# A change to a kernel

A Trainium2 kernel in raw Bass for eight cores. Each change is traced through the code before it is run; then its result is given, and at the end why.

## The inputs

The reference program's inputs, by name, type and shape, before any split over the cores:

~~~text
x: float32 [32, 128, 128]
ctx_1024: float32 [32, 128, 128]
mask_BxSxS2_ik1: int32 [32, 128, 128]
L0_attn_phazor_init_re: float32 [128]
L0_attn_phazor_init_im: float32 [128]
L0_attn_phazor_angle: float32 [128]
L0_attn_ln_minus_ln_phazor_abs: float32 [128]
L0_attn_last_conv_re: float32 [128]
L0_attn_last_conv_im: float32 [128]
L0_attn_ln_phazor_scale: float32 [128]
L0_xattn_Wq: float32 [128, 128]
L0_xattn_bq: float32 [128]
L0_xattn_Wk: float32 [128, 128]
L0_xattn_bk: float32 [128]
L0_xattn_Wv: float32 [128, 128]
L0_xattn_bv: float32 [128]
L0_xattn_Wo: float32 [128, 128]
L0_xattn_bo: float32 [128]
L0_ffn_w_gate: float32 [352, 128]
L0_ffn_w_up: float32 [352, 128]
L0_ffn_w_down: float32 [128, 352]
~~~

## The kernel

This version passes the check below. Parts that the changes do not touch are left out, as marked.

~~~python
from contextlib import ExitStack
import numpy as np
import concourse.bass as bass
from concourse import mybir
F32 = mybir.dt.float32
BF16 = mybir.dt.bfloat16
I32 = mybir.dt.int32
ALU = mybir.AluOpType
ACT = mybir.ActivationFunctionType
AX_X = mybir.AxisListType.X
CORES = 8
P = 128
BATCH = 32
B = BATCH // CORES
S = 128
D = 128
H = 16
DK = D // H
G = 4
NG = H // G
F = 352
NT = -(-F // P)
FT = [(c, min(P, F - c)) for c in range(0, F, P)]
WCOLS = 2 * NT * P + F
BLOCK = 16
NX, NB, NW = D // BLOCK, F // BLOCK, WCOLS // BLOCK
EPS = 1e-5
SCALE = DK ** -0.5
MASKED = -float(2 ** 60)
TINY_SCALE = 1e-12
TIE_DOWN = 1.0 + 2.0 ** -22
MAGIC_UNIT = 2.0 ** 22
LEAST_MAGIC = MAGIC_UNIT * (1.0 + 2.0 ** -7)
TWO_PI = 6.283185307179586
TURN = 6.283185
ROUND = 1.5 * 2.0 ** 23
Q_PARTS = (0, 0, 0, 1, 1, 2)
K_PARTS = (0, 1, 2, 0, 1, 0)
PAIRS = len(Q_PARTS)
Q_GATHERS = ((0, 1), (1, 2), (2, B))
HL = H // 2
TILE = P // 2
MROWS = 2
STEPS = S + 1
PAR = 7
EARLY = PAR + STEPS + P
LATE = 4 * D + 3 + D + H
def build_decoder(nc, x, early, late, ctx, mask, wf, out):
    with ExitStack() as stack:
        def sb(name, shape, dt=F32):
            return stack.enter_context(nc.sbuf_tensor(name, shape, dt))
        def each(name, shape, dt=F32):
            return [sb(f"{name}{b}", shape, dt) for b in range(B)]
        def sem(name):
            return stack.enter_context(nc.semaphore(name))
        bank = [stack.enter_context(nc.psum_tensor(f"bank{i}", [P, 512], F32)) for i in range(8)]
        X = sb("X", [P, B, D])
        EARLY_SB = sb("EARLY_SB", [P, EARLY])
        LATE_SB = sb("LATE_SB", [P, LATE])
        CTXT = sb("CTXT", [P, B * S])
        MI = sb("MI", [P, B * S], I32)
        WF = sb("WF", [P, WCOLS])
        par = EARLY_SB[:, 0:PAR]
        steps = EARLY_SB[:, PAR:PAR + STEPS]
        IF = EARLY_SB[:, PAR + STEPS:EARLY]
        WT = LATE_SB[:, 0:4 * D].rearrange("p (j d) -> p j d", j=4)
        bv = LATE_SB[:, 4 * D + 2:4 * D + 3]
        BO = LATE_SB[:, 4 * D + 3:5 * D + 3]
        heads = LATE_SB[:, 5 * D + 3:LATE]
        IB = sb("IB", [P, P], BF16)
        minus_IB = sb("minus_IB", [P, P], BF16)
        SEL = sb("SEL", [MROWS * H, H], BF16)
# ... lines 73 to 80 left out
        GC = sb("GC", [P, 4])
        AB = sb("AB", [P, 2, S])
        ab_tmp = sb("ab_tmp", [P, 2, S])
        DECAY = sb("DECAY", [P, 2, S])
        carry_tmp = sb("carry_tmp", [P, S])
        carry_sum = sb("carry_sum", [P, S])
        carry = sb("carry", [P, S])
        ST1, ST2, ST3 = (each(f"ST{i}_", [P, 6]) for i in (1, 2, 3))
        MV1, MV2, MV3 = (each(f"MV{i}_", [P, 2]) for i in (1, 2, 3))
        VE1, VE2, VE3 = (each(f"VE{i}_", [P, 1]) for i in (1, 2, 3))
        RS1, RS2, RS3 = (each(f"RS{i}_", [P, 1]) for i in (1, 2, 3))
        XN1 = each("XN1_", [P, D])
        U = each("U", [P, 2, S])
        W = each("W", [P, 2, S])
        M = each("M", [P, 2, S])
        X1 = each("X1_", [P, D])
        X1B = each("X1B", [P, D])
        XN2 = each("XN2_", [P, D])
        XT = each("XT", [P, S])
        QPARTS = sb("QPARTS", [P, 3, B * S], BF16)
        KPARTS = sb("KPARTS", [P, 3, B * S], BF16)
        QS = sb("QS", [P, HL, B * S], BF16)
        KS = sb("KS", [P, HL, B * S], BF16)
        BQK = sb("BQK", [P, 2])
        VZ = sb("VZ", [P, B, H, 32])
        MB = sb("MB", [P, B * S], BF16)
        NM = each("NM", [P, H])
        MS = each("MS", [P, MROWS, H], BF16)
        MT = each("MT", [MROWS * H, S], BF16)
        PT = [[[sb(f"PT{i}_{r}{e}", [P, G * S]) for e in range(2)] for r in range(2)] for i in range(2)]
        OT = each("OT", [P, 2 * S])
        RZ = each("RZ", [P, H])
        ON = each("ON", [P, D])
        ONT = each("ONT", [P, S])
        X2 = each("X2_", [P, D])
        XN3 = each("XN3_", [P, D])
        XQ = each("XQ", [P, D])
        XQT = each("XQT", [P, S])
        SG = each("SG", [P, F])
        HH = each("HH", [P, F])
        HQ = each("HQ", [P, F])
        HQT = each("HQT", [P, NT, S])
        OUT = each("OUT", [P, D])
        WFQ = sb("WFQ", [P, WCOLS])
        WGU = sb("WGU", [P, 2, F])
        WD = sb("WD", [P, NT, D])
        class Fp4:
# ... lines 128 to 141 left out
        pool_const, filler_ready = sem("pool_const"), sem("filler_ready")
        vz_clear, vz_ones = sem("vz_clear"), sem("vz_ones")
        ib_ready, sel_ready = sem("ib_ready"), sem("sel_ready")
        turn_steps, decay_steps, forward_steps, carry_steps = (
            sem(f"{n}_steps") for n in ("turn", "decay", "forward", "carry"))
        gate_steps, ni_ready = sem("gate_steps"), sem("ni_ready")
        warmed = sem("warmed")
        act_table = sem("act_table")
        ab_ready, carry_ready = sem("ab_ready"), sem("carry_ready")
        stat1, mv1, ve1, rs1, xn1_ready = (sem(n) for n in ("stat1", "mv1", "ve1", "rs1", "xn1_ready"))
        stat2, mv2, ve2, rs2, xn2_ready = (sem(n) for n in ("stat2", "mv2", "ve2", "rs2", "xn2_ready"))
        stat3, mv3, ve3, rs3, xn3_ready = (sem(n) for n in ("stat3", "mv3", "ve3", "rs3", "xn3_ready"))
        xn1T_done, u_ready, w_ready, m_ready = (sem(n) for n in ("xn1T_done", "u_ready", "w_ready", "m_ready"))
        x1_done, x1_ready, x1b_ready = sem("x1_done"), sem("x1_ready"), sem("x1b_ready")
        xT_done, xt_ready = sem("xT_done"), sem("xt_ready")
        k_done, v_done, q_done = sem("k_done"), sem("v_done"), sem("q_done")
        kp1_ready, kp2_ready, kp3_ready = (sem(f"k{n}_ready") for n in ("p1", "p2", "p3"))
        qp1_ready, qp2_ready, qp3_ready = (sem(f"q{n}_ready") for n in ("p1", "p2", "p3"))
        k_less, q_less = sem("k_less"), sem("q_less")
        v_ready = sem("v_ready")
        mb_ready = sem("mb_ready")
        ks_in = sem("ks_in")
        ks_clear, qs_clear = sem("ks_clear"), sem("qs_clear")
        bias_done, bias_ready = sem("bias_done"), sem("bias_ready")
        qs_in = [sem(f"qs_in{n}") for n in range(len(Q_GATHERS))]
        qs_in_pool = sem("qs_in_pool")
        s_done, max_done, m1_ready, m2_ready = (sem(n) for n in ("s_done", "max_done", "m1_ready", "m2_ready"))
        mT_done, mt_ready = sem("mT_done"), sem("mt_ready")
        st_done, exp_done, pv_done, ot_ready, oT_done = (
            sem(n) for n in ("st_done", "exp_done", "pv_done", "ot_ready", "oT_done"))
        rz_ready, on_ready, onT_done, ont_ready = (sem(n) for n in ("rz_ready", "on_ready", "onT_done", "ont_ready"))
        x2_done, x2_ready = sem("x2_done"), sem("x2_ready")
        w_max, w_nudged, w_scale, w_inv, w_norm, w_abs, w_magic, w_sum, w_grid, wfq_ready = (
            sem(f"w_{n}") for n in ("max", "nudged", "scale", "inv", "norm", "abs", "magic", "sum", "grid", "q_ready"))
        wT_done, wgu_ready, wd_ready = sem("wT_done"), sem("wgu_ready"), sem("wd_ready")
        x_stage = [sem(f"x_stage{b}") for b in range(B)]
        h_stage = [sem(f"h_stage{b}") for b in range(B)]
        xq_ready, hq_ready = ([sem(f"{n}q_ready{b}") for b in range(B)] for n in "xh")
        xqT_done, xqt_ready = sem("xqT_done"), sem("xqt_ready")
        gu_done, sg_ready, hh_ready = sem("gu_done"), sem("sg_ready"), sem("hh_ready")
        hT_done, hqt_ready = sem("hT_done"), sem("hqt_ready")
        down_done, out_ready = sem("down_done"), sem("out_ready")
        out_stored = sem("out_stored")
        k_ps, v_ps = bank[0][:], bank[1][:]
        q_ps, bias_ps = bank[4][:, 0:S], bank[4][:, S:S + 2]
        xn1T_ps, x1_ps, xT_ps = bank[5][:, 0:S], bank[6][:, 0:D], bank[7][:, 0:S]
        mT_ps = bank[6][0:MROWS * H, 384:384 + S // 2].bitcast(BF16)
        pv_ps, oT_ps = bank[4][:, 0:2 * S], bank[4][:, 2 * S:4 * S]
        onT_ps, x2_ps = bank[4][:, 0:S], bank[4][:, S:2 * S]
        gate_ps, xqT_ps = bank[5][:, 0:F], bank[5][:, F:F + S]
        up_ps = bank[6][:, 0:F]
        hT_ps, down_ps = bank[7][:, 0:NT * S], bank[7][:, NT * S:NT * S + D]
        def row(b):
            return slice(b * S, (b + 1) * S)
        bq, bk = BQK[:, 0:1], BQK[:, 1:2]
        def half(e):
            return slice(e * TILE, (e + 1) * TILE)
        def blocks(a):
            return a.rearrange("p (n e) -> p n e", e=BLOCK)
        def spread(a, n):
            return a.unsqueeze(2).broadcast_to([P, n, BLOCK])
        block = stack.enter_context(nc.Block())
        @block.sync
        def _(sp):
            def load(dst, src, arrived):
                sp.dma_start(dst, src).then_inc(arrived, 16)
            def gather_k(c):
                part = K_PARTS[c]
                sp.wait_ge(ks_clear, 1)
                sp.wait_ge((kp1_ready, kp2_ready, kp3_ready)[part], 1)
                sp.dma_start(KS[c:P:DK, :, :], KPARTS[:, part, :]).then_inc(ks_in, 16)
            def gather_q(n, c):
                part, (first, end) = Q_PARTS[c], Q_GATHERS[n]
                cols = slice(first * S, end * S)
                sp.wait_ge(qs_clear, 1)
                sp.wait_ge((qp1_ready, qp2_ready, qp3_ready)[part], end)
                sp.dma_start(QS[c:P:DK, :, cols], QPARTS[:, part, cols]).then_inc(qs_in[n], 16)
            def store(b):
                sp.wait_ge(out_ready, b + 1)
                sp.dma_start(out[b], OUT[b][:]).then_inc(out_stored, 16)
# ... lines 222 to 256 left out
        def _(pool):
# ... lines 258 to 260 left out
            def power(ve, rs, done, rs_done, b):
                pool.wait_ge(done, b + 1)
                pool.tensor_tensor(rs[b][:], ve[b][:], neg_half[:], ALU.pow).then_inc(rs_done, 1)
            def mask_bias(b):
                pool.wait_ge(mask_in, 16)
                pool.tensor_scalar(MB[:, row(b)], MI[:, row(b)], 0.0, MASKED, ALU.is_equal, ALU.mult)\
                    .then_inc(mb_ready, 1)
            def carry_decay():
                pool.wait_ge(carry_steps, 2)
                pool.tensor_tensor(carry[:], carry_sum[:], mag[:], ALU.mult).then_inc(carry_ready, 1)
            def bias_o(b):
                pool.wait_ge(x1_ready, b + 1)
                pool.wait_ge(late_in, 16)
                pool.tensor_tensor(X1B[b][:], X1[b][:], BO, ALU.add).then_inc(x1b_ready, 1)
            def clear_v(n):
                pool.memset(VZ[:, 2 * n:2 * n + 2], 0.0).then_inc(vz_clear, 1)
            def ones_v():
                pool.wait_ge(vz_clear, 2)
                for e in range(2):
                    pool.memset(VZ[:].rearrange("p b (r e) c -> p (b r) e c", e=2)
                                [:, :, e, 16 + DK * e:16 + DK * (e + 1)], 1.0).then_inc(vz_ones, 1)
            def clear_q():
                pool.memset(QS[:].bitcast(F32), 0.0).then_inc(qs_clear, 1)
            def gather_q0(c):
                part = Q_PARTS[c]
                pool.wait_ge(qs_clear, 1)
                pool.wait_ge((qp1_ready, qp2_ready, qp3_ready)[part], 1)
                pool.dma_start(QS[c:P:DK, :, row(0)], QPARTS[:, part, row(0)]).then_inc(qs_in_pool, 16)
            def power1(b):
                power(VE1, RS1, ve1, rs1, b)
            def power2(b):
                power(VE2, RS2, ve2, rs2, b)
            def power3(b):
                power(VE3, RS3, ve3, rs3, b)
# ... lines 295 to 315 left out
            def divide(q, stage, src):
                pool.wait_ge(stage, 4)
                pool.tensor_tensor(blocks(q.norm[:]), blocks(src[:]), spread(q.inv[:], q.n), ALU.mult)\
                    .then_inc(stage, 1)
            def rescale(q, stage, dst, dst_ready):
                pool.wait_ge(stage, 8)
                pool.tensor_tensor(blocks(dst[:]), blocks(q.grid[:]), spread(q.minus_scale[:], q.n), ALU.mult)\
                    .then_inc(dst_ready, 1)
            def divide_x(b):
                divide(q_x[b], x_stage[b], XN3[b])
            def rescale_x(b):
                rescale(q_x[b], x_stage[b], XQ[b], xq_ready[b])
            def divide_h(b):
                divide(q_h[b], h_stage[b], HH[b])
            def rescale_h(b):
                rescale(q_h[b], h_stage[b], HQ[b], hq_ready[b])
            pool.wait_ge(pool_const, 2)
            clear_q()
            clear_v(0)
            clear_v(1)
            power1(0)
            power1(1)
            carry_decay()
            power1(2)
            ones_v()
            power2(0)
            power1(3)
            mask_bias(0)
            power2(1)
            gather_q0(2)
            gather_q0(4)
            mask_bias(1)
            power2(2)
            mask_bias(2)
            mask_bias(3)
            power2(3)
            bias_o(0)
            bias_o(1)
            bias_o(2)
            bias_o(3)
            weights(0, 0)
            weights(1, 0)
            weights(0, 1)
            weights(2, 0)
            weights(1, 1)
            weights(0, 2)
            weights(1, 2)
            weights(0, 3)
            weights(2, 1)
            weights(1, 3)
            weights(2, 2)
            weights(2, 3)
            power3(0)
            power3(1)
            power3(2)
# ... lines 371 to 378 left out
        def _(act):
            def preload():
                act.wait_ge(pool_const, 2)
                act.activation(warm[:, 1:2], warm[:, 0:1], ACT.Exp).then_inc(warmed, 1)
            def decay():
                act.wait_ge(early_in, 16)
                act.activation(col[:, 0:1], par[:, 5:6], ACT.Exp).then_inc(act_table, 1)
            def decay_powers():
                act.wait_ge(decay_steps, 1)
                act.activation(col[:, 2:3], col[:, 1:2], ACT.Exp).then_inc(act_table, 1)
                act.activation(mag[:], steps[:, 1:STEPS], ACT.Exp, scale=col[:, 1:2]).then_inc(act_table, 1)
            def sines():
                act.wait_ge(turn_steps, 7)
                act.activation(wave[:], ang[:], ACT.Sin, scale=TURN).then_inc(act_table, 1)
            def reload():
                act.wait_ge(warmed, 1)
                act.activation(warm[:, 1:2], warm[:, 0:1], ACT.Exp).then_inc(warmed, 1)
            def identity():
                act.activation(IB[:], IF, ACT.Identity).then_inc(ib_ready, 1)
            def minus_identity():
                act.activation(minus_IB[:], IF, ACT.Identity, scale=-1.0).then_inc(ni_ready, 1)
            def first_x():
                act.dma_start(X[:, 0:1, :], x[:, 0:1, :]).then_inc(x_in[0], 16)
            def forward_terms():
                act.wait_ge(act_table, 4)
                act.wait_ge(gate_steps, 2)
                act.activation(ab_tmp[:], wave[:, :, 0:S], ACT.Identity, scale=GC[:, 1:2]).then_inc(forward_steps, 1)
            def carry_sin():
                act.wait_ge(act_table, 4)
                act.wait_ge(gate_steps, 2)
                act.activation(carry_tmp[:], wave[:, 1, 1:STEPS], ACT.Identity, scale=GC[:, 3:4])\
                    .then_inc(carry_steps, 1)
            def take_bias():
                act.wait_ge(bias_done, 1)
                act.activation(BQK[:], bias_ps, ACT.Identity).then_inc(bias_ready, 1)
            def keys():
                act.wait_ge(k_done, 1)
                act.wait_ge(bias_ready, 1)
                act.activation(KPARTS[:, 0, :], k_ps, ACT.Identity, bias=bk).then_inc(kp1_ready, 1)
            def values():
                act.wait_ge(v_done, 1)
                act.wait_ge(vz_ones, 2)
                v = v_ps.rearrange("p (r e d) -> p r e d", e=2, d=DK)
                vz = VZ[:].rearrange("p b (r e) c -> p (b r) e c", e=2)
                for e in range(2):
                    act.activation(vz[:, :, e, DK * e:DK * (e + 1)], v[:, :, e, :], ACT.Identity).then_inc(v_ready, 1)
            def selector():
                act.wait_ge(late_in, 16)
                act.activation(SEL[:], heads[0:MROWS * H], ACT.Identity).then_inc(sel_ready, 1)
            def keys_second():
                act.wait_ge(k_less, 1)
                act.activation(KPARTS[:, 1, :], k_ps, ACT.Identity, bias=bk).then_inc(kp2_ready, 1)
            def keys_third():
                act.wait_ge(k_less, 2)
                act.activation(KPARTS[:, 2, :], k_ps, ACT.Identity, bias=bk).then_inc(kp3_ready, 1)
            def take_x1(b):
                act.wait_ge(stat2, b + 1)
                act.activation(X1[b][:], x1_ps, ACT.Identity).then_inc(x1_ready, 1)
            def take_xT(b):
                act.wait_ge(xT_done, b + 1)
                act.activation(XT[b][:], xT_ps, ACT.Identity).then_inc(xt_ready, 1)
            def take_q(b):
                act.wait_ge(q_done, b + 1)
                act.activation(QPARTS[:, 0, row(b)], q_ps, ACT.Identity, bias=bq).then_inc(qp1_ready, 1)
            def second_q(b):
                act.wait_ge(q_less, 2 * b + 1)
                act.activation(QPARTS[:, 1, row(b)], q_ps, ACT.Identity, bias=bq).then_inc(qp2_ready, 1)
            def third_q(b):
                act.wait_ge(q_less, 2 * b + 2)
                act.activation(QPARTS[:, 2, row(b)], q_ps, ACT.Identity, bias=bq).then_inc(qp3_ready, 1)
            def take_weights():
                act.wait_ge(wT_done, 1)
                act.activation(WGU[:, 0, :], gate_ps, ACT.Identity).then_inc(wgu_ready, 1)
                act.activation(WGU[:, 1, :], up_ps, ACT.Identity).then_inc(wgu_ready, 1)
                for j, (c, rows) in enumerate(FT):
                    act.activation(WD[0:rows, j, :], hT_ps[0:rows, j * D:(j + 1) * D], ACT.Identity)\
                        .then_inc(wd_ready, 1)
            def take_mT(b):
                act.wait_ge(mT_done, b + 1)
                act.activation(MT[b][:], mT_ps, ACT.Identity).then_inc(mt_ready, 1)
            def exps(b, r, e):
                act.wait_ge(st_done, 2 * b + r + 1)
                if b >= 2:
                    act.wait_ge(pv_done, b - 1)
                act.activation(PT[b % 2][r][e][:], bank[2 + e][:], ACT.Exp, scale=SCALE).then_inc(exp_done, 1)
            def take_o(b):
                act.wait_ge(pv_done, b + 1)
                act.activation(OT[b][:], pv_ps, ACT.Identity).then_inc(ot_ready, 1)
            def take_on(b):
                act.wait_ge(onT_done, b + 1)
                act.activation(ONT[b][:], onT_ps, ACT.Identity, bias=bv).then_inc(ont_ready, 1)
            def take_x2(b):
                act.wait_ge(x2_done, b + 1)
                act.activation(X2[b][:], x2_ps, ACT.Identity).then_inc(x2_ready, 1)
            def take_xq(b):
                act.wait_ge(xqT_done, b + 1)
                act.activation(XQT[b][:], xqT_ps, ACT.Identity).then_inc(xqt_ready, 1)
            def gate(b):
                act.wait_ge(gu_done, b + 1)
                act.activation(SG[b][:], gate_ps, ACT.Silu).then_inc(sg_ready, 1)
            def absolute_x(b):
                act.wait_ge(x_stage[b], 5)
                act.activation(q_x[b].magic[:], q_x[b].norm[:], ACT.Abs, scale=MAGIC_UNIT).then_inc(x_stage[b], 1)
            def absolute_h(b):
                act.wait_ge(h_stage[b], 5)
                act.activation(q_h[b].magic[:], q_h[b].norm[:], ACT.Abs, scale=MAGIC_UNIT).then_inc(h_stage[b], 1)
            def weights_abs(j):
                w = slice(j * NT * P, min((j + 1) * NT * P, WCOLS))
                act.wait_ge(w_norm, j + 1)
                act.activation(q_w.magic[:, w], q_w.norm[:, w], ACT.Abs, scale=MAGIC_UNIT).then_inc(w_abs, 1)
            def take_h(b):
                act.wait_ge(hT_done, b + 1)
                act.activation(HQT[b][:, 0:NT - 1, :], hT_ps[:, 0:(NT - 1) * S], ACT.Identity).then_inc(hqt_ready, 1)
                rows = FT[-1][1]
                act.activation(HQT[b][0:rows, NT - 1, :], hT_ps[0:rows, (NT - 1) * S:NT * S], ACT.Identity)\
                    .then_inc(hqt_ready, 1)
            def take_out(b):
                act.wait_ge(down_done, b + 1)
                act.activation(OUT[b][:], down_ps, ACT.Identity).then_inc(out_ready, 1)
            first_x()
            preload()
            decay()
            identity()
            decay_powers()
            sines()
            forward_terms()
            carry_sin()
            reload()
            minus_identity()
            take_bias()
            keys()
            selector()
            keys_second()
            take_x1(0)
            keys_third()
            values()
            take_x1(1)
            take_xT(0)
            take_q(0)
            second_q(0)
            third_q(0)
            take_x1(2)
            take_xT(1)
            take_q(1)
            second_q(1)
            third_q(1)
            take_x1(3)
            take_xT(2)
            take_q(2)
            second_q(2)
            third_q(2)
            take_xT(3)
            take_q(3)
            second_q(3)
            take_mT(0)
            third_q(3)
            exps(0, 0, 0)
# ... lines 536 to 594 left out
        def _(dve):
            def turns():
                dve.wait_ge(early_in, 16)
                dve.scalar_tensor_tensor(col[:, 3:4], par[:, 4:5], 1.0 / TWO_PI, par[:, 6:7], ALU.mult, ALU.mult)\
                    .then_inc(turn_steps, 1)
            def whole_turns():
                dve.wait_ge(turn_steps, 1)
                dve.tensor_scalar(col[:, 4:5], col[:, 3:4], ROUND, ROUND, ALU.add, ALU.subtract).then_inc(turn_steps, 1)
            def part_turns():
                dve.wait_ge(turn_steps, 2)
                dve.tensor_tensor(col[:, 5:6], col[:, 3:4], col[:, 4:5], ALU.subtract).then_inc(turn_steps, 1)
            def angles():
                dve.wait_ge(turn_steps, 3)
                dve.tensor_scalar(ang[:, 0, :], steps, col[:, 5:6], 0.25, ALU.mult, ALU.add).then_inc(turn_steps, 1)
                dve.tensor_scalar(ang[:, 1, :], steps, col[:, 5:6], None, ALU.mult).then_inc(turn_steps, 1)
            def whole_angles():
                dve.wait_ge(turn_steps, 5)
                dve.tensor_scalar(rnd[:], ang[:], ROUND, ROUND, ALU.add, ALU.subtract).then_inc(turn_steps, 1)
            def part_angles():
                dve.wait_ge(turn_steps, 6)
                dve.tensor_tensor(ang[:], ang[:], rnd[:], ALU.subtract).then_inc(turn_steps, 1)
            def exponent():
                dve.wait_ge(act_table, 1)
                dve.scalar_tensor_tensor(col[:, 1:2], col[:, 0:1], -1.0, par[:, 6:7], ALU.mult, ALU.mult)\
                    .then_inc(decay_steps, 1)
            def decays():
                dve.wait_ge(act_table, 2)
                dve.tensor_scalar(DECAY[:], steps[:, 0:S].unsqueeze(1).broadcast_to([P, 2, S]), 1.0, col[:, 2:3],
                                  ALU.min, ALU.mult).then_inc(decay_steps, 1)
            def phazor_gate():
                dve.wait_ge(act_table, 2)
                dve.tensor_scalar(col[:, 6:7], col[:, 2:3], -1.0, 1.0, ALU.mult, ALU.add).then_inc(gate_steps, 1)
            def gate_factors():
                dve.wait_ge(gate_steps, 1)
                dve.tensor_scalar(GC[:], par[:, 0:4], col[:, 6:7], None, ALU.mult).then_inc(gate_steps, 1)
            cos, sin = wave[:, 0, :], wave[:, 1, :]
            def forward_cos():
                dve.wait_ge(forward_steps, 1)
                dve.scalar_tensor_tensor(AB[:, 0, :], cos[:, 0:S], GC[:, 0:1], ab_tmp[:, 1, :],
                                         ALU.mult, ALU.subtract).then_inc(ab_ready, 1)
            def forward_sin():
                dve.wait_ge(forward_steps, 1)
                dve.scalar_tensor_tensor(AB[:, 1, :], sin[:, 0:S], GC[:, 0:1], ab_tmp[:, 0, :],
                                         ALU.mult, ALU.add).then_inc(ab_ready, 1)
            def carry_cos():
                dve.wait_ge(carry_steps, 1)
                dve.scalar_tensor_tensor(carry_sum[:], cos[:, 1:STEPS], GC[:, 2:3], carry_tmp[:],
                                         ALU.mult, ALU.subtract).then_inc(carry_steps, 1)
            def aggregate(b, st, mv, st_done, mv_done):
                dve.wait_ge(st_done, b + 1)
                dve.bn_aggr(mv[b][:], st[b][:]).then_inc(mv_done, 1)
            def add_eps(b, mv, ve, mv_done, ve_done):
                dve.wait_ge(mv_done, b + 1)
                dve.tensor_scalar(ve[b][:], mv[b][:, 1:2], EPS, None, ALU.add).then_inc(ve_done, 1)
            def stats1(b):
                dve.wait_ge(x_in[min(b, 2)], 16)
                dve.bn_stats(ST1[b][:], X[:, b, :]).then_inc(stat1, 1)
            def aggregate1(b):
                aggregate(b, ST1, MV1, stat1, mv1)
            def eps1(b):
                add_eps(b, MV1, VE1, mv1, ve1)
            def stats2(b):
                dve.wait_ge(x1_done, b + 1)
                dve.bn_stats(ST2[b][:], x1_ps).then_inc(stat2, 1)
            def aggregate2(b):
                aggregate(b, ST2, MV2, stat2, mv2)
            def eps2(b):
                add_eps(b, MV2, VE2, mv2, ve2)
            def stats3(b):
                dve.wait_ge(x2_ready, b + 1)
                dve.bn_stats(ST3[b][:], X2[b][:]).then_inc(stat3, 1)
            def aggregate3(b):
                aggregate(b, ST3, MV3, stat3, mv3)
            def eps3(b):
                add_eps(b, MV3, VE3, mv3, ve3)
            def norm1(b):
                dve.wait_ge(rs1, b + 1)
                dve.tensor_scalar(XN1[b][:], X[:, b, :], MV1[b][:, 0:1], RS1[b][:], ALU.subtract, ALU.mult)\
                    .then_inc(xn1_ready, 1)
            def turn_back(b):
                dve.wait_ge(xn1T_done, b + 1)
                dve.wait_ge(act_table, 4)
                dve.tensor_tensor(U[b][:], xn1T_ps.unsqueeze(1).broadcast_to([P, 2, S]), wave[:, :, 0:S],
                                  ALU.mult).then_inc(u_ready, 1)
            def scan(b):
# ... lines 680 to 684 left out
            def turn_forward(b):
                dve.wait_ge(w_ready, b + 1)
                dve.wait_ge(ab_ready, 2)
                dve.tensor_tensor(M[b][:], W[b][:], AB[:], ALU.mult).then_inc(m_ready, 1)
            def weights_max():
                dve.wait_ge(wf_in, 16)
                dve.tensor_reduce(q_w.max[:], blocks(WF[:]), AX_X, ALU.max, apply_absolute_value=True)\
                    .then_inc(w_max, 1)
            def weights_scale():
# ... lines 694 to 698 left out
            def weights_inverse():
                dve.wait_ge(w_nudged, 1)
                dve.reciprocal(q_w.inv[:], q_w.nudged[:]).then_inc(w_inv, 1)
            def weights_magic(j):
                w = slice(j * NT * P, min((j + 1) * NT * P, WCOLS))
                dve.wait_ge(w_abs, j + 1)
                dve.tensor_scalar(q_w.magic[:, w], q_w.magic[:, w], LEAST_MAGIC, None, ALU.max).then_inc(w_magic, 1)
            def clear_k():
                dve.memset(KS[:].bitcast(F32), 0.0).then_inc(ks_clear, 1)
            def maxima(b, r, e):
                dve.wait_ge(s_done, 2 * b + r + 1)
                dve.tensor_reduce(NM[b][:, 2 * G * r + e:2 * G * (r + 1):2],
                                  bank[e][:].rearrange("p (j k) -> p j k", j=G),
                                  AX_X, ALU.max).then_inc(max_done, 1)
            def max_first(b):
                dve.wait_ge(max_done, NG * (b + 1))
                dve.tensor_scalar(MS[b][:, 0, :], NM[b][:], -1.0, None, ALU.mult).then_inc(m1_ready, 1)
            def max_second(b):
                dve.wait_ge(m1_ready, b + 1)
                dve.scalar_tensor_tensor(MS[b][:, 1, :], NM[b][:], -1.0, MS[b][:, 0, :], ALU.mult, ALU.subtract)\
                    .then_inc(m2_ready, 1)
            o = oT_ps.rearrange("p (t c) -> p t c", c=32)
            def invert_sums(b):
                dve.wait_ge(oT_done, b + 1)
                dve.reciprocal(RZ[b][:].rearrange("p (t e) -> p t e", e=2),
                               o[:, :, 16:32].rearrange("p t (e d) -> p t e d", e=2)[:, :, :, 0])\
                    .then_inc(rz_ready, 1)
            def normalise(b):
                dve.wait_ge(rz_ready, b + 1)
                dve.tensor_tensor(ON[b][:].rearrange("p (t e d) -> p t e d", e=2, d=DK),
                                  o[:, :, 0:16].rearrange("p t (e d) -> p t e d", e=2),
                                  RZ[b][:].rearrange("p (t e) -> p t e", e=2).unsqueeze(3)
                                  .broadcast_to([P, H // 2, 2, DK]), ALU.mult).then_inc(on_ready, 1)
            def norm2(b):
                dve.wait_ge(rs2, b + 1)
# ... lines 734 to 736 left out
            def norm3(b):
                dve.wait_ge(rs3, b + 1)
                dve.tensor_scalar(XN3[b][:], X2[b][:], MV3[b][:, 0:1], RS3[b][:], ALU.subtract, ALU.mult)\
                    .then_inc(xn3_ready, 1)
            def quantise(step, q, stage, src, src_ready, b, dst, dst_ready):
                if step == 0:
                    dve.wait_ge(src_ready, b + 1)
                    dve.tensor_reduce(q.max[:], blocks(src[:]), AX_X, ALU.max, apply_absolute_value=True)\
                        .then_inc(stage, 1)
                elif step == 1:
# ... lines 747 to 766 left out
                else:
                    dve.wait_ge(stage, 8)
                    dve.tensor_tensor(blocks(dst[:]), blocks(q.grid[:]), spread(q.minus_scale[:], q.n), ALU.mult)\
                        .then_inc(dst_ready, 1)
            def quantise_x(b, step):
                quantise(step, q_x[b], x_stage[b], XN3[b], xn3_ready, b, XQ[b], xq_ready[b])
            def hidden(b):
                dve.wait_ge(sg_ready, b + 1)
                dve.tensor_tensor(HH[b][:], SG[b][:], up_ps, ALU.mult).then_inc(hh_ready, 1)
            def quantise_h(b, step):
                quantise(step, q_h[b], h_stage[b], HH[b], hh_ready, b, HQ[b], hq_ready[b])
# ... lines 778 to 944 left out
        def _(pe):
            def keep_warm(n, when):
                spare = bank[2] if when in ("start", "end") else bank[7]
                if when == "front done":
                    pe.wait_ge(xt_ready, B)
                if when == "weights taken":
                    pe.wait_ge(wd_ready, NT)
                if when == "end":
                    pe.wait_ge(exp_done, NG * B)
                for _ in range(n):
                    pe.matmul(spare[:], filler[:, 0:P], filler[:], start=True, stop=True)
            pe.wait_ge(filler_ready, 1)
            def turn_x(b):
                pe.wait_ge(xn1_ready, b + 1)
                pe.wait_ge(early_in, 16)
                if b >= 1:
                    pe.wait_ge(u_ready, b)
                pe.transpose(xn1T_ps, XN1[b][:], IF).then_inc(xn1T_done, 1)
            def add_carry(b):
                if b >= 1:
                    pe.wait_ge(x1_ready, b)
                pe.wait_ge(x_in[min(b, 2)], 16)
                pe.wait_ge(carry_ready, 1)
                pe.matmul(x1_ps, IF, X[:, b, :], start=True, stop=False, skip_group_check=True)
                pe.matmul(x1_ps, carry[:], IF, start=False, stop=False, skip_group_check=True)
            def add_conv(b):
                pe.wait_ge(m_ready, b + 1)
                pe.matmul(x1_ps, M[b][:, 0, :], IF, start=False, stop=False, skip_group_check=True)
                pe.matmul(x1_ps, M[b][:, 1, :], IF, start=False, stop=True, skip_group_check=True)\
                    .then_inc(x1_done, 1)
            def turn_x2(b):
                pe.wait_ge(xn2_ready, b + 1)
                if b >= 1:
                    pe.wait_ge(xt_ready, b)
                pe.transpose(xT_ps, XN2[b][:], IF).then_inc(xT_done, 1)
            def by_half(dst, w, src):
                for e in range(2):
                    mm = pe.matmul(dst[half(e), :], w[:, e:P:2], src, start=True, stop=True)
                return mm
            def order_bias():
                pe.wait_ge(late_in, 16)
                by_half(bias_ps, IF, LATE_SB[:, 4 * D:4 * D + 2]).then_inc(bias_done, 1)
            def project_q(b):
                pe.wait_ge(xt_ready, b + 1)
                pe.wait_ge(bias_ready, 1)
                if b >= 1:
                    pe.wait_ge(qp3_ready, b)
                by_half(q_ps, WT[:, 0, :], XT[b][:]).then_inc(q_done, 1)
            def less_q(b, part):
                pe.wait_ge((qp1_ready, qp2_ready)[part], b + 1)
                pe.matmul(q_ps, minus_IB[:], QPARTS[:, part, row(b)], start=False, stop=True,
                          skip_group_check=True).then_inc(q_less, 1)
            def less_k(part):
                pe.wait_ge((kp1_ready, kp2_ready)[part], 1)
                pe.wait_ge(ni_ready, 1)
                pe.matmul(k_ps, minus_IB[:], KPARTS[:, part, :], start=False, stop=True,
                          skip_group_check=True).then_inc(k_less, 1)
            def project_k():
                pe.wait_ge(late_in, 16)
                pe.wait_ge(ctx_in, 16)
                by_half(k_ps, WT[:, 1, :], CTXT[:]).then_inc(k_done, 1)
            def project_v():
                for b in range(B):
                    mm = pe.matmul(v_ps[:, row(b)], CTXT[:, row(b)], WT[:, 2, :], start=True, stop=True)
                mm.then_inc(v_done, 1)
            def scores(b, r):
                n = 2 * b + r
                if n == 0:
                    pe.wait_ge(kp3_ready, 1)
                    pe.wait_ge(v_ready, 2)
                    pe.wait_ge(ib_ready, 1)
                    pe.wait_ge(ks_in, 16 * PAIRS)
                if r == 0:
                    pe.wait_ge(mb_ready, b + 1)
                for i, (first, _) in enumerate(Q_GATHERS):
                    if r == 0 and b == first:
                        pe.wait_ge(qs_in[i], 16 * (PAIRS if i else PAIRS - 2))
                if n == 0:
                    pe.wait_ge(qs_in_pool, 16 * 2)
                for e in range(2):
                    if n >= 1:
                        pe.wait_ge(max_done, 2 * n - 1 + e)
                    pe.matmul(bank[e][:], IB[:], MB[:, row(b)].unsqueeze(1).broadcast_to([P, G, S]),
                              start=True, stop=False, skip_group_check=True)
                for j in range(G):
                    for e in range(2):
                        mm = pe.matmul(bank[e][:, j * S:(j + 1) * S], QS[half(e), G * r + j, row(b)],
                                       KS[half(e), G * r + j, row(b)],
                                       start=False, stop=(j == G - 1), skip_group_check=True)
                mm.then_inc(s_done, 1)
            def turn_max(b):
                pe.wait_ge(m2_ready, b + 1)
                if b == 0:
                    pe.wait_ge(x1_ready, B)
                if b == B - 1:
                    pe.wait_ge(wgu_ready, 2)
                pe.transpose(mT_ps, MS[b][:].rearrange("p m h -> p (m h)"), IB[:]).then_inc(mT_done, 1)
            def scores_T(b, r):
                n = 2 * b + r
                for e in range(2):
                    if n >= 1:
                        pe.wait_ge(exp_done, 2 * n - 1 + e)
                    pe.matmul(bank[2 + e][:], MB[:, row(b)], IB[:].unsqueeze(1).broadcast_to([P, G, S]),
                              start=True, stop=False, skip_group_check=True)
                for j in range(G):
                    for e in range(2):
                        pe.matmul(bank[2 + e][:, j * S:(j + 1) * S], KS[half(e), G * r + j, row(b)],
                                  QS[half(e), G * r + j, row(b)],
                                  start=False, stop=False, skip_group_check=True)
            def less_max(b, r):
                pe.wait_ge(mt_ready, b + 1)
                if b == 0 and r == 0:
                    pe.wait_ge(sel_ready, 1)
                for e in range(2):
                    for j in range(G):
                        h = 2 * (G * r + j) + e
                        mm = pe.matmul(bank[2 + e][:, j * S:(j + 1) * S],
                                       SEL[:, h:h + 1].broadcast_to([MROWS * H, S]), MT[b][:],
                                       start=False, stop=(j == G - 1), skip_group_check=True)
                mm.then_inc(st_done, 1)
            def weigh_v(b, r):
                pe.wait_ge(exp_done, NG * b + 2 * r + 2)
                if r == 0 and b == 0:
                    pe.wait_ge(qp3_ready, B)
                elif r == 0:
                    pe.wait_ge(x2_ready, b)
                for e in range(2):
                    for t in range(4):
                        h = 8 * r + 2 * t + e
                        mm = pe.matmul(pv_ps[32 * t:32 * (t + 1), r * S:(r + 1) * S], VZ[:, b, h, :],
                                       PT[b % 2][r][e][:, t * S:(t + 1) * S], start=(e == 0), stop=(e == 1),
                                       skip_group_check=True, tile_position=(0, 32 * t))
                if r == 1:
                    mm.then_inc(pv_done, 1)
            def turn_o(b):
                pe.wait_ge(ot_ready, b + 1)
                for r in range(2):
                    mm = pe.transpose(oT_ps[:, r * S:(r + 1) * S], OT[b][:, r * S:(r + 1) * S], IF)
                mm.then_inc(oT_done, 1)
            def turn_on(b):
                pe.wait_ge(on_ready, b + 1)
                pe.transpose(onT_ps, ON[b][:], IF).then_inc(onT_done, 1)
            def project_o(b):
                pe.wait_ge(x1b_ready, b + 1)
                pe.wait_ge(ont_ready, b + 1)
                pe.matmul(x2_ps, IF, X1B[b][:], start=True, stop=False, skip_group_check=True)
                pe.matmul(x2_ps, ONT[b][:], WT[:, 3, :], start=False, stop=True, skip_group_check=True)\
                    .then_inc(x2_done, 1)
            def turn_weights():
                pe.wait_ge(u_ready, B)
                pe.wait_ge(x1_ready, B)
                pe.wait_ge(xt_ready, B)
                pe.wait_ge(wfq_ready, 3)
                for side, dst in enumerate((gate_ps, up_ps)):
                    for j, (c, rows) in enumerate(FT):
                        at = (side * NT + j) * P
                        pe.transpose(dst[:, c:c + rows], WFQ[0:rows, at:at + P], IF[0:rows, 0:rows])
                for j, (c, rows) in enumerate(FT):
                    at = 2 * NT * P + c
                    mm = pe.transpose(hT_ps[0:rows, j * D:(j + 1) * D], WFQ[:, at:at + rows], IF)
                mm.then_inc(wT_done, 1)
            def turn_xq(b):
                pe.wait_ge(xq_ready[b], 1)
                if b == 0:
                    pe.wait_ge(wgu_ready, 1)
                else:
                    pe.wait_ge(sg_ready, b)
                pe.transpose(xqT_ps, XQ[b][:], IF).then_inc(xqT_done, 1)
            def gate_up(b):
                pe.wait_ge(xqt_ready, b + 1)
                pe.wait_ge(wgu_ready, 2)
                if b >= 1:
                    pe.wait_ge(hh_ready, b)
                pe.matmul(gate_ps, XQT[b][:], WGU[:, 0, :], start=True, stop=True)
                pe.matmul(up_ps, XQT[b][:], WGU[:, 1, :], start=True, stop=True).then_inc(gu_done, 1)
            def turn_h(b):
                pe.wait_ge(hq_ready[b], 1)
# ... lines 1122 to 1125 left out
                for j, (c, rows) in enumerate(FT):
                    mm = pe.transpose(hT_ps[0:rows, j * S:(j + 1) * S], HQ[b][:, c:c + rows], IF)
                mm.then_inc(hT_done, 1)
            def down(b):
                pe.wait_ge(hqt_ready, 2 * (b + 1))
                pe.wait_ge(x2_ready, b + 1)
                pe.matmul(down_ps, IF, X2[b][:], start=True, stop=False, skip_group_check=True)
                for j, (c, rows) in enumerate(FT):
                    mm = pe.matmul(down_ps, HQT[b][0:rows, j, :], WD[0:rows, j, :], start=False, stop=(j == NT - 1),
                                   skip_group_check=True)
                mm.then_inc(down_done, 1)
            keep_warm(14, 'start')
            turn_x(0)
            keep_warm(3, 'start')
            order_bias()
            project_k()
            turn_x(1)
            keep_warm(3, 'start')
            add_carry(0)
            add_conv(0)
            less_k(0)
            project_v()
            turn_x(2)
            add_carry(1)
            less_k(1)
            add_conv(1)
            keep_warm(2, 'start')
            turn_x2(0)
            turn_x(3)
            keep_warm(1, 'start')
            project_q(0)
            add_carry(2)
            less_q(0, 0)
            add_conv(2)
            less_q(0, 1)
            turn_x2(1)
            keep_warm(1, 'start')
            project_q(1)
            keep_warm(1, 'start')
            add_carry(3)
            less_q(1, 0)
            add_conv(3)
            less_q(1, 1)
            turn_x2(2)
            keep_warm(2, 'start')
            project_q(2)
            scores(0, 0)
            less_q(2, 0)
            scores_T(0, 0)
            less_q(2, 1)
            scores(0, 1)
            turn_x2(3)
            project_q(3)
            keep_warm(1, 'front done')
            less_q(3, 0)
            keep_warm(2, 'front done')
            less_q(3, 1)
            keep_warm(2, 'front done')
            turn_max(0)
            scores(1, 0)
            less_max(0, 0)
            keep_warm(1, 'front done')
            scores(1, 1)
            scores_T(0, 1)
            less_max(0, 1)
            weigh_v(0, 0)
            turn_max(1)
            scores_T(1, 0)
            weigh_v(0, 1)
            scores(2, 0)
            less_max(1, 0)
            turn_o(0)
            scores_T(1, 1)
            turn_on(0)
            less_max(1, 1)
            scores(2, 1)
            project_o(0)
            weigh_v(1, 0)
            turn_max(2)
            scores_T(2, 0)
            weigh_v(1, 1)
            scores(3, 0)
            less_max(2, 0)
            turn_o(1)
            scores_T(2, 1)
            turn_on(1)
            less_max(2, 1)
            scores(3, 1)
            project_o(1)
            turn_weights()
            weigh_v(2, 0)
            turn_max(3)
            turn_xq(0)
            scores_T(3, 0)
            weigh_v(2, 1)
            less_max(3, 0)
            turn_o(2)
            gate_up(0)
            scores_T(3, 1)
            turn_on(2)
            less_max(3, 1)
            project_o(2)
            weigh_v(3, 0)
            weigh_v(3, 1)
            turn_xq(1)
            keep_warm(2, 'end')
            turn_o(3)
            gate_up(1)
            turn_on(3)
            keep_warm(3, 'end')
            project_o(3)
            turn_xq(2)
            keep_warm(2, 'end')
            gate_up(2)
            keep_warm(1, 'end')
            turn_h(0)
            keep_warm(3, 'end')
            down(0)
# ... lines 1244 to 1258 left out
def kernel(x, ctx_1024, mask_BxSxS2_ik1, L0_attn_phazor_init_re, L0_attn_phazor_init_im, L0_attn_phazor_angle,
# ... lines 1260 to 1286 left out
    wf[:, 2 * NT * P:] = arr(L0_ffn_w_down)
    nc = bacc.Bacc("TRN2", target_bir_lowering=False, num_devices=CORES)
    def dram(name, a):
        return nc.dram_tensor(name, a.shape, mybir.dt.from_np(a.dtype), kind="ExternalInput").ap()
# ... lines 1291 to 1301 left out
    y = nc.dram_tensor("y", (B, S, D), F32, kind="ExternalOutput").ap()
    build_decoder(nc, *args, y)
    r = run_bass_kernel_spmd(nc, in_maps, core_ids=list(range(CORES)))
    return np.concatenate([r.results[c]["y"] for c in range(CORES)], axis=0)
~~~

## The check

Each version is built for the chip and then run in the instruction-level simulator with its race detector on. The run must end, and the outputs must be finite and agree with the reference within bounds. A version can fail by a data race, a semaphore race, a deadlock, NaN or inf, wrong values, a read of memory that it has not written, or a refusal by the build. The simulator fills memory that was never written with NaN and refuses most reads of bytes that still belong to an earlier tile.

## Change 1, to the kernel above

~~~diff
--- before.py
+++ after.py
@@ -41,6 +41,7 @@
 HL = H // 2
 TILE = P // 2
 MROWS = 2
+MASK_PIECES = B
 STEPS = S + 1
 PAR = 7
 EARLY = PAR + STEPS + P
@@ -104,6 +105,7 @@
         BQK = sb("BQK", [P, 2])
         VZ = sb("VZ", [P, B, H, 32])
         MB = sb("MB", [P, B * S], BF16)
+        MBT = sb("MBT", [P, B * S], BF16)
         NM = each("NM", [P, H])
         MS = each("MS", [P, MROWS, H], BF16)
         MT = each("MT", [MROWS * H, S], BF16)
@@ -159,7 +161,8 @@
         qp1_ready, qp2_ready, qp3_ready = (sem(f"q{n}_ready") for n in ("p1", "p2", "p3"))
         k_less, q_less = sem("k_less"), sem("q_less")
         v_ready = sem("v_ready")
-        mb_ready = sem("mb_ready")
+        mb_ready, mbT_done, mbt_ready = sem("mb_ready"), sem("mbT_done"), sem("mbt_ready")
+        far_done, farT_done = sem("far_done"), sem("farT_done")
         ks_in = sem("ks_in")
         ks_clear, qs_clear = sem("ks_clear"), sem("qs_clear")
         bias_done, bias_ready = sem("bias_done"), sem("bias_ready")
@@ -185,6 +188,7 @@
         k_ps, v_ps = bank[0][:], bank[1][:]
         q_ps, bias_ps = bank[4][:, 0:S], bank[4][:, S:S + 2]
         xn1T_ps, x1_ps, xT_ps = bank[5][:, 0:S], bank[6][:, 0:D], bank[7][:, 0:S]
+        mbT_ps = bank[3][:, 0:B * S // 2].bitcast(BF16)
         mT_ps = bank[6][0:MROWS * H, 384:384 + S // 2].bitcast(BF16)
         pv_ps, oT_ps = bank[4][:, 0:2 * S], bank[4][:, 2 * S:4 * S]
         onT_ps, x2_ps = bank[4][:, 0:S], bank[4][:, S:2 * S]
@@ -453,6 +457,9 @@
                 for j, (c, rows) in enumerate(FT):
                     act.activation(WD[0:rows, j, :], hT_ps[0:rows, j * D:(j + 1) * D], ACT.Identity)\
                         .then_inc(wd_ready, 1)
+            def take_mask():
+                act.wait_ge(mbT_done, 1)
+                act.activation(MBT[:], mbT_ps, ACT.Identity).then_inc(mbt_ready, 1)
             def take_mT(b):
                 act.wait_ge(mT_done, b + 1)
                 act.activation(MT[b][:], mT_ps, ACT.Identity).then_inc(mt_ready, 1)
@@ -512,6 +519,7 @@
             take_x1(0)
             keys_third()
             values()
+            take_mask()
             take_x1(1)
             take_xT(0)
             take_q(0)
@@ -1007,25 +1015,48 @@
                 for b in range(B):
                     mm = pe.matmul(v_ps[:, row(b)], CTXT[:, row(b)], WT[:, 2, :], start=True, stop=True)
                 mm.then_inc(v_done, 1)
-            def scores(b, r):
+            def turn_mask():
+                pe.wait_ge(mb_ready, MASK_PIECES)
+                pe.wait_ge(ib_ready, 1)
+                for b in range(B):
+                    mm = pe.transpose(mbT_ps[:, row(b)], MB[:, row(b)], IB[:])
+                mm.then_inc(mbT_done, 1)
+            def add_mask(dst, m, b, g, first):
+                return pe.matmul(dst[:].rearrange("p (j s) -> p j s", j=G)[:, :, half(g)], m[half(g), row(b)],
+                                 IB[half(g), half(g)].unsqueeze(1).broadcast_to([TILE, G, TILE]),
+                                 start=first, stop=False, skip_group_check=True)
+            def far_mask(b, r):
                 n = 2 * b + r
                 if n == 0:
                     pe.wait_ge(kp3_ready, 1)
                     pe.wait_ge(v_ready, 2)
-                    pe.wait_ge(ib_ready, 1)
+                    pe.wait_ge(mbt_ready, 1)
+                for e in range(2):
+                    if n >= 1:
+                        pe.wait_ge(max_done, 2 * n - 1 + e)
+                    mm = add_mask(bank[e], MBT, b, 1 - e, True)
+                mm.then_inc(far_done, 1)
+            def far_mask_T(b, r):
+                n = 2 * b + r
+                if n == 0:
+                    pe.wait_ge(mbt_ready, 1)
+                for e in range(2):
+                    if n >= 1:
+                        pe.wait_ge(exp_done, 2 * n - 1 + e)
+                    mm = add_mask(bank[2 + e], MB, b, 1 - e, True)
+                mm.then_inc(farT_done, 1)
+            def scores(b, r):
+                n = 2 * b + r
+                if n == 0:
                     pe.wait_ge(ks_in, 16 * PAIRS)
-                if r == 0:
-                    pe.wait_ge(mb_ready, b + 1)
                 for i, (first, _) in enumerate(Q_GATHERS):
                     if r == 0 and b == first:
                         pe.wait_ge(qs_in[i], 16 * (PAIRS if i else PAIRS - 2))
                 if n == 0:
                     pe.wait_ge(qs_in_pool, 16 * 2)
+                pe.wait_ge(far_done, n + 1)
                 for e in range(2):
-                    if n >= 1:
-                        pe.wait_ge(max_done, 2 * n - 1 + e)
-                    pe.matmul(bank[e][:], IB[:], MB[:, row(b)].unsqueeze(1).broadcast_to([P, G, S]),
-                              start=True, stop=False, skip_group_check=True)
+                    add_mask(bank[e], MBT, b, e, False)
                 for j in range(G):
                     for e in range(2):
                         mm = pe.matmul(bank[e][:, j * S:(j + 1) * S], QS[half(e), G * r + j, row(b)],
@@ -1040,12 +1071,9 @@
                     pe.wait_ge(wgu_ready, 2)
                 pe.transpose(mT_ps, MS[b][:].rearrange("p m h -> p (m h)"), IB[:]).then_inc(mT_done, 1)
             def scores_T(b, r):
-                n = 2 * b + r
+                pe.wait_ge(farT_done, 2 * b + r + 1)
                 for e in range(2):
-                    if n >= 1:
-                        pe.wait_ge(exp_done, 2 * n - 1 + e)
-                    pe.matmul(bank[2 + e][:], MB[:, row(b)], IB[:].unsqueeze(1).broadcast_to([P, G, S]),
-                              start=True, stop=False, skip_group_check=True)
+                    add_mask(bank[2 + e], MB, b, e, False)
                 for j in range(G):
                     for e in range(2):
                         pe.matmul(bank[2 + e][:, j * S:(j + 1) * S], KS[half(e), G * r + j, row(b)],
@@ -1146,6 +1174,7 @@
             less_k(0)
             project_v()
             turn_x(2)
+            turn_mask()
             add_carry(1)
             less_k(1)
             add_conv(1)
@@ -1169,10 +1198,13 @@
             turn_x2(2)
             keep_warm(2, 'start')
             project_q(2)
+            far_mask(0, 0)
+            far_mask_T(0, 0)
             scores(0, 0)
             less_q(2, 0)
             scores_T(0, 0)
             less_q(2, 1)
+            far_mask(0, 1)
             scores(0, 1)
             turn_x2(3)
             project_q(3)
@@ -1181,38 +1213,50 @@
             keep_warm(2, 'front done')
             less_q(3, 1)
             keep_warm(2, 'front done')
+            far_mask(1, 0)
             turn_max(0)
             scores(1, 0)
             less_max(0, 0)
             keep_warm(1, 'front done')
+            far_mask(1, 1)
+            far_mask_T(0, 1)
             scores(1, 1)
             scores_T(0, 1)
             less_max(0, 1)
+            far_mask_T(1, 0)
             weigh_v(0, 0)
             turn_max(1)
             scores_T(1, 0)
+            far_mask(2, 0)
             weigh_v(0, 1)
             scores(2, 0)
             less_max(1, 0)
             turn_o(0)
+            far_mask_T(1, 1)
+            turn_on(0)
             scores_T(1, 1)
-            turn_on(0)
+            far_mask(2, 1)
             less_max(1, 1)
             scores(2, 1)
             project_o(0)
+            far_mask_T(2, 0)
             weigh_v(1, 0)
             turn_max(2)
             scores_T(2, 0)
+            far_mask(3, 0)
             weigh_v(1, 1)
             scores(3, 0)
             less_max(2, 0)
             turn_o(1)
+            far_mask_T(2, 1)
+            turn_on(1)
             scores_T(2, 1)
-            turn_on(1)
+            far_mask(3, 1)
             less_max(2, 1)
             scores(3, 1)
             project_o(1)
             turn_weights()
+            far_mask_T(3, 0)
             weigh_v(2, 0)
             turn_max(3)
             turn_xq(0)
@@ -1220,6 +1264,7 @@
             weigh_v(2, 1)
             less_max(3, 0)
             turn_o(2)
+            far_mask_T(3, 1)
             gate_up(0)
             scores_T(3, 1)
             turn_on(2)
~~~

### Trace

1. The diff, in order.
   - Constant `MASK_PIECES = B` (4).
   - SBUF `MBT` [128, 512] bf16.
   - Semaphores `mbT_done`, `mbt_ready`, `far_done`, `farT_done`.
   - PSUM view `mbT_ps`: bank 3, fp32 columns 0:256 seen as 512 bf16.
   - ACT `take_mask`, called between `values()` and `take_x1(1)`.
   - PE `turn_mask`, `add_mask`, `far_mask`, `far_mask_T`. `scores` and `scores_T` now wait on the far halves and add the near half.
   - PE order: `turn_mask()` after `turn_x(2)` and before `add_carry(1)`. The far calls are placed ahead of their scores, and `turn_on(0)` and `turn_on(1)` move before `scores_T`.

2. Mask algebra. `add_mask` has stationary `m[half(g), row(b)]` (K=64, 128 columns), moving `IB[half(g), half(g)]` repeated G=4 times (64×4×64), and output columns `half(g)` of each of four 128-column groups, so N=256. The output is out[p, s] = m[s, p]. With `MBT` this is MB[p, s], which the removed `IB.T @ MB` gave; with `MB` it is MB[s, p], which the removed `MB.T @ IB` gave. Both operands sit on the same partitions, 0:64 or 64:128. Values and shapes agree.

3. Accumulation bits. The far half uses `start=True` and the near half `start=False`. The Trainium skill's PSUM page says that `first_mm` clears the bits over the whole 2 KiB bank for the quadrants written, and that a later matmul without it overwrites where the bit is clear. For bank 0, n=0: far writes columns 64:128 of each group and clears the rest, near overwrites columns 0:64, then the score products add everywhere. Could a `keep_warm` on bank 2 come between? The last `'start'` call stands before `project_q(2)`, ahead of `far_mask_T(0, 0)`. Later calls use bank 7 until `'end'`, which waits for `exp_done` of 16. Nothing intrudes.

4. Row tiles. Bank e takes the far half from rows of tile 1-e, then near half and scores from tile e. The PSUM page reports a collision when different row tiles write one bank together. `pe.wait_ge(far_done, n + 1)` and `pe.wait_ge(farT_done, 2 * b + r + 1)` stand between them. The increment is on the e=1 matmul only; the tensor engine page says that matmuls end in program order, so it covers e=0 as well.

5. Bank 3 reuse. Four bf16 transposes write 256 bytes each at offsets 0, 256, 512 and 768, in aligned even runs. ACT reads them after `mbT_done` of 1, and `far_mask_T(0, 0)` waits `mbt_ready` of 1 before it writes bank 3. No earlier printed PE write touches bank 3. `MBT` is written whole before `far_mask` reads it. Banks 0 and 1 are guarded by `kp3_ready` and `v_ready`, now in `far_mask`. The bf16 output equals the input dtype of the transpose.

6. Moved waits on maxima. `far_mask(1, 0)` needs `max_done` of 3 and 4, from `scores(0, 1)`, already issued. `far_mask(2, 0)` needs 7 and 8, which `turn_max(1)` just before it already required through `m2_ready`. `far_mask(3, 1)` needs 13 and 14, from `scores(3, 0)`, issued. The PE order supplies them.

7. Moved waits on exps. `far_mask_T(1, 0)` needs `exp_done` of 4, now before `turn_max(1)`; formerly that wait came after it. If ACT placed `take_mT(1)` before `exps(0, 1, 1)` this would block, but those ACT order lines are left out, so nothing is concluded. `turn_on(0)` passes only `scores_T(1, 1)`, which increments nothing that another engine waits for.

8. When can `turn_mask` pass its first wait, `pe.wait_ge(mb_ready, MASK_PIECES)`, that is `mb_ready` of 4? The printed increment is in `mask_bias`, one per call, on Pool. Pool's printed order is `power2(0)`, `power1(3)`, `mask_bias(0)`, `power2(1)`, `gather_q0(2)`, `gather_q0(4)`, `mask_bias(1)`, `power2(2)`, `mask_bias(2)`, `mask_bias(3)`. The diff leaves this order alone.

9. Pool up to the first piece. `power2(0)` waits `ve2` of 1. That comes from `eps2(0)`, `aggregate2(0)`, and `stats2(0)`, which waits `x1_done` of 1. PE issued `add_conv(0)` before `turn_mask`, so this arrives. `power1(3)` rests on the loaded input's statistics. `mask_bias(0)` then gives `mb_ready` = 1.

10. Pool's next call, `power2(1)`, executes `pool.wait_ge(done, b + 1)` with `done` = `ve2`, so `ve2` of 2. `eps2(1)` waits `mv2` of 2, `aggregate2(1)` waits `stat2` of 2, and `stats2(1)` runs `dve.wait_ge(x1_done, b + 1)`, so `x1_done` of 2. Its increment is on the last matmul of `add_conv(1)`.

11. Where is `add_conv(1)` on PE? The order is `turn_x(2)`, `turn_mask()`, `add_carry(1)`, `less_k(1)`, `add_conv(1)`. PE's sequencer stands at the `mb_ready` wait inside `turn_mask` and does not reach it. The reorder window in the tensor engine page pulls only weight loads ahead and does not carry matmuls past a wait. So PE waits for 4 with the count at 1, Pool waits for `ve2` of 2 with the count at 1, and DVE waits for `x1_done` of 2. The cycle closes.

12. Could anything break the cycle? The gathers waiting in Pool depend on `qp1_ready` and `qp2_ready` from `project_q(0)`, which is also behind `turn_mask`, so even without `power2(1)` Pool would stall before `mask_bias(1)`. ACT joins the stall: `take_mask` waits `mbT_done`, with `take_x1(1)` behind it. In the earlier version PE first waited for `mb_ready` of 1 in `scores(0, 0)`, long after `add_conv(1)`, and for each later piece only at its own batch.

13. Weighing. The mask algebra, bits, row tiles and bank 3 use hold on the printed lines. The possible stall of step 7 is later and rests on unseen lines. The cycle of steps 8 to 12 needs no particular timing: four mask pieces are demanded before the batch-1 convolution, while pieces 1 to 3 are queued on Pool behind the statistics of that convolution. The forecast is a hang early in the front part, before any score is computed.

Verdict before the run: it deadlocks (chance of passing: 3 in 100).

### Result

The version deadlocked.

~~~text
DeadlockException: Deadlock detected!
simulate(): machine quiescent with 8 timeline(s) still parked — deadlock:
  Core 0: PE waits for PL, PL waits for DVE, DVE waits for PE.
  Core 0: PE is stuck at I-867 (EventSemaphore, just before kernel.py:1022): mb_ready (Sem160) is 1 and must be >= 4. PL I-169 (TensorScalarPtr, kernel.py:270) would add 1, but comes 5 instructions after I-161, where PL is stuck; 2 more instructions would add to it.
  Core 0: PL is stuck at I-161 (TensorTensor, kernel.py:267): ve2 (Sem131) is 1 and must be >= 2. DVE I-550 (TensorScalarPtr, kernel.py:656) would add 1, but comes 4 instructions after I-543, where DVE is stuck; 2 more instructions would add to it.
  Core 0: DVE is stuck at I-543 (BNStats, kernel.py:666): x1_done (Sem143) is 1 and must be >= 2. PE I-882 (Matmult, kernel.py:981) would add 1, but comes 11 instructions after I-867, where PE is stuck; 2 more instructions would add to it.
  Core 0: ACT is stuck at I-271 (Activation, kernel.py:437): k_less (Sem157) is 1 and must be >= 2. PE I-879 (Matmult, kernel.py:1008) would add 1, but comes 9 instructions after I-867, where PE is stuck.
  Core 0: SP is stuck at I-76 (DMACopy, kernel.py:216): kp3_ready (Sem153) is 0 and must be >= 1. ACT I-271 (Activation, kernel.py:437) would add 1, but ACT is stuck at it.
~~~

## Trying a fix

Steps 8 to 12 found it: PE needs `mb_ready` (1) of 4, Pool needs `ve2` (1) of 2, DVE needs `x1_done` (1) of 2. Pool must issue pieces 1 to 3 before `power2(1)`; moving them keeps the early whole-mask transpose.

~~~diff
--- before.py
+++ after.py
@@ -346,11 +346,11 @@
             power1(3)
             mask_bias(0)
+            mask_bias(1)
+            mask_bias(2)
+            mask_bias(3)
             power2(1)
             gather_q0(2)
             gather_q0(4)
-            mask_bias(1)
             power2(2)
-            mask_bias(2)
-            mask_bias(3)
             power2(3)
             bias_o(0)
~~~

All four mask pieces share the wait for `mask_in` of 16, which piece 0 already passed in the failing run, so `mb_ready` reaches 4 without PE's batch 1. The transpose then frees `less_k(1)` and `add_conv(1)`. No count or space changes. The remaining risk is the stall of step 7, or a like one at `far_mask_T(3, 1)` before `gate_up(0)`, since ACT's later order is left out. Chance of passing: 77 in 100.

The patched version passed the check.

The pass confirms that the ring is gone and that step 7's possible stall does not occur in the simulator; the patched version was not run on a chip. The patch cures the fault and keeps the whole change. It gives up `power2(1)` and the gathers being queued ahead of pieces 1 to 3. "Pool must issue pieces 1 to 3" holds only with `turn_mask()` left in place: `turn_mask()` could instead move behind `add_conv(2)`, with `take_mask()` moved later to match (inferred from the printed order, not run).

## Why change 1 failed

The rule comes from the code and the message: a queue that waits in order cannot wait for work which another queue holds behind this queue's own later instruction. Before the change, each batch's wait for `b + 1` pieces in `scores` protected these lines, the first of them after `add_conv(1)`.

A chip would likely hang too (not run): the Trainium skill's page on debugging hangs names unsatisfiable semaphore waits as a cause.

The trace in hindsight. The forecast of the trace was right; steps 8 to 11 decided it. A statement in step 12 is false: "ACT joins the stall: `take_mask` waits `mbT_done`". ACT stops earlier, in `keys_third`, which the message shows at I-271 with `k_less` 1 and needing 2; `values()` and `take_mask()` come after it. The cycle does not depend on this. Step 7 left a doubt about the ACT order, which rested on left-out lines; the failing run stopped before that point, and only the pass of the patched version settles it for the simulator.

To carry over. When a change makes one engine wait earlier for several pieces from another, list every wait that stands ahead of the last piece on the producing queue and trace each back, to see whether it needs work that the waiting engine issues only later.
